# A change to a kernel

A Trainium2 kernel in raw Bass. Each change is traced through the code before it is run; then its result is given, and at the end why.

## The inputs

From the reference program:

~~~python
kernel_name = 'mk_conv_preact_d4_conv_nchw16_e4bbe3'
~~~

The reference program's inputs, by name, type and shape:

~~~text
x: float32 [16, 16, 256, 256]
L0_conv_weight: float32 [16, 16, 3, 3]
L1_conv_W1: float32 [4, 1, 3, 3]
L1_conv_b1: float32 [4]
L1_conv_Wred: float32 [1, 4, 1, 1]
L1_conv_bred: float32 [1]
L1_conv_Wspan: float32 [9, 1, 1, 1]
L1_conv_bspan: float32 [9]
L1_conv_W2: float32 [16, 64, 3, 3]
L1_conv_b2: float32 [16]
L1_conv_Weca: float32 [3]
L2_conv_w: float32 [16]
L2_conv_b: float32 [1]
~~~

## The kernel

This version passes the check below. Parts that the changes do not touch are left out, as marked.

~~~python
from contextlib import ExitStack
import concourse.bass as bass
from concourse import mybir
IMAGES, CHANNELS, SIDE = 16, 16, 256
FEATURES = 4
BLOCK = 8
BLOCKS = SIDE // BLOCK
HALF = BLOCKS // 2
PAD = SIDE + 2
PIXELS = SIDE * SIDE
PAIRS = BLOCKS // 2
P = 128
GROUPS = 4
ROW_N = CHANNELS * PAD
EULER = 2.718281828459045
XSLOTS = 2
WINDOW = 6
# ... lines 18 to 23 stand in the diff
def window_pairs(s):
    if s == 0:
# ... lines 26 to 35 left out
        for part in range(PARTS):
# ... lines 37 to 41 left out
PASSES, REST = pass_table()
def build(nc, x, consts, n_scr, out):
# ... lines 44 to 48 left out
    with ctx:
        def sb(name, shape):
            return ctx.enter_context(nc.sbuf_tensor(name, shape, f32))
        def sem(name):
            return ctx.enter_context(nc.semaphore(name))
        xt = sb("xt", [P, XSLOTS * BLOCKS, PAD])
        rt = sb("rt", [P, 4, 2, GROUPS * PAD])
        hs = sb("hs", [P, 2 * BLOCK * PAD])
        near_t = sb("near_t", [P, RING_T, PAD])
        near_b = sb("near_b", [P, RING_B + 2, PAD])
        ft = sb("ft", [P, GROUPS, 2, PAD])
        fb = sb("fb", [P, GROUPS, 2, SIDE])
        ti = sb("ti", [P, GROUPS, 2, SIDE])
# ... lines 62 to 71 stand in the diff
        wq = sb("wq", [P, 32])
        wab = sb("wab", [P, 2, 2, 3, 32])
        w2 = sb("w2", [P, 2, TAPS, 32])
        wl = sb("wl", [P, P])
        wls = sb("wls", [P, P])
        avg = sb("avg", [P, 5, P])
        ident = sb("ident", [P, P])
        bcol = sb("bcol", [P, 6])
        zero = sb("zero", [P, 129])
        expo = sb("expo", [P, 2])
        bnx, bn1, bn3 = (sb(n, [P, PAIRS, 6]) for n in ("bnx", "bn1", "bn3"))
        mvh, gsh, tvh = sb("mvh", [P, 2]), sb("gsh", [P, 4]), sb("tvh", [P, 4])
        mvt, gst, tvt = sb("mvt", [P, 2]), sb("gst", [P, 4]), sb("tvt", [P, 4])
        rs = [sb(f"rs{k}", [P, 2]) for k in range(4)]
        nb0 = sb("nb0", [P, 1])
        sv_new, sv = sb("sv_new", [P, 4]), sb("sv", [P, 4])
# ... lines 88 to 92 left out
        gate = sb("gate", [P, 1])
        ad = sb("ad", [P, 2])
        ab = sb("ab", [P, 2])
# ... lines 96 to 100 left out
        lim = sb("lim", [P, 4])
        inv = sb("inv", [P, 1])
        binv = sb("binv", [P, 1])
# ... lines 104 to 118 stand in the diff
        x_stats, x1_stats, x3_stats = sem("x_stats"), sem("x1_stats"), sem("x3_stats")
        stat_ready, group_ready, var_ready, rstd_ready = (
            [sem(f"{n}_{k}") for k in range(4)] for n in ("stat_ready", "group_ready", "var_ready", "rstd_ready"))
# ... lines 122 to 129 stand in the diff
        nt_loaded = [sem("near_t_even_loaded"), sem("near_t_odd_loaded")]
        nb_loaded = [sem("near_b_even_loaded"), sem("near_b_odd_loaded")]
        c_summed, c_used = sem("c_summed"), sem("c_used")
        pool_ready, logit_ready, glog_ready, gexp_ready = sem("pool_ready"), sem("logit_ready"), sem("glog_ready"), sem("gexp_ready")
        wl_ready, bias2_ready = sem("wl_ready"), sem("bias2_ready")
# ... lines 135 to 146 stand in the diff
        def windows(d):
            return range(2 * d, min(2 * d + 2, WINDOWS))
        def landed(bottom, t):
# ... lines 150 to 155 left out
        def loaded(t):
            return 16 * R_DMAS * sum(len(windows(v % STEPS)) for v in range(t % 2, t + 1, 2))
        def blocks(img, b, n):
            at = (img % XSLOTS) * BLOCKS + b
# ... lines 160 to 170 stand in the diff
            loads = [(w0[:, :, :], consts["w0"]), (w1[:, :, :], consts["w1"]), (wq[:, :], consts["wq"]),
                     (wab[:, :, :, :, :], consts["wab"]), (w2[:, :, :, :], consts["w2"]),
                     (wl[:, :], consts["wl"]), (avg[:, :, :], consts["avg"]), (ident[:, :], consts["ident"]),
                     (bcol[:, :], consts["bcol"])]
# ... lines 175 to 186 stand in the diff
                for dx in range(3):
                    up, down = 32 * dx, 32 * dx + 16
                    last, first, cols = xt[112:128, :, :], xt[0:16, :, :], slice(dx, dx + SIDE)
# ... lines 190 to 193 left out
                    for at, b, rows, src, n_blocks in parts:
                        sp.dma_start(halo[half][at:at + 16, b:b + n_blocks, :],
                                     rows[:, src:src + n_blocks, cols]).then_inc(halo_loaded[half], 16)
            def near_top(i, d):
                t = i * STEPS + d
                sp.wait_ge(ti_made, t + 1)
                for s in windows(d):
# ... lines 201 to 235 stand in the diff
            for row in (0, SIDE + 1):
                sp.dma_start(n_scr[row, :].rearrange("(p w) -> p w", w=129), zero[0:ROW_N // 129, :]).then_inc(borders_in, 16)
# ... lines 238 to 244 stand in the diff
            fills = [(zero[:, :], 0.0), (expo[:, :], -0.5), (euler[:, :], EULER), (ft[:, :, :, :], 0.0),
                     (near_t[:, :, :], 0.0), (near_b[:, :, :], 0.0)]
# ... lines 247 to 250 left out
            def rstd(img, k, src):
                pool.wait_ge(var_ready[k], img + 1)
                nc.gpsimd.tensor_tensor(rs[k][:, :], src[:, 2:4], expo[:, :], ALU.pow).then_inc(rstd_ready[k], 1)
# ... lines 254 to 266 stand in the diff
                for s in windows(d):
                    for slot, pair in window_pairs(s):
                        need(pool, c_summed, i * UNITS + ((pair - RING_B) // 4 + 1 if pair >= RING_B else 0))
# ... lines 270 to 302 stand in the diff
            pe.wait_ge(const_made, MADE)
            def group_stats(img, k, small, mv, mats):
                pe.wait_ge(stat_ready[k], img + 1)
                for m, mat in enumerate(mats):
                    last = nc.tensor.matmul(small[:, 2 * m:2 * m + 2], avg[:, mat, :], mv[:, :], start=True, stop=True)
# ... lines 308 to 315 stand in the diff
                kind = 0 if half == 0 else n == 1 and 2 or 1
                for g in range(GROUPS):
                    for a in range(2):
                        row = 32 * (2 * turn + a)
                        last = nc.tensor.matmul(psum[32 * g:32 * g + 32, a, 0:SIDE * n], w1[row:row + 30, kind, :],
# ... lines 321 to 378 left out
            def head_groups(n):
                if n is not None:
                    group_stats(n, 0, small_h, mvh, (0, 1))
            def head_bias(n):
                if n is not None:
                    pe.wait_ge(w0_ready, (n + 1) * 4)
                    for k in range(3):
                        nc.tensor.matmul(small_h[:, 8:9], w0s[:, k, :], gsh[:, 0:1], start=(k == 0), stop=False)
                    nc.tensor.matmul(small_h[:, 8:9], w0s[0:96, 3, :], gsh[0:96, 2:3], start=False, stop=True).then_inc(bias0_ready, 1)
            def tail_logit(t):
                pe.wait_ge(ti_made, (t + 1) * STEPS)
                pe.wait_ge(pool_ready, t + 1)
                nc.tensor.matmul(small_t[:, 0:1], avg[:, 4, :], pooled[:, 0:1], start=True, stop=True).then_inc(logit_ready, 1)
# ... lines 392 to 425 stand in the diff
                    pe.wait_ge(halo_loaded[0], (n + 1) * HALO_DMAS * 16)
                if q == 1:
                    pe.wait_ge(nb0_ready, n + 1)
# ... lines 429 to 431 left out
                at = (n % XSLOTS) * BLOCKS + 2 * q
                for k in range(3):
                    nc.tensor.matmul(psum[:, q % 2, :], w0s[:, k, :], xt[:, at:at + 2, k:k + SIDE], start=(k == 0), stop=False)
                b = 2 * q % HALF
                nc.tensor.matmul(psum[:, q % 2, :], w0s[0:96, 3, :], halo[2 * q // HALF][:, b:b + 2, :],
# ... lines 437 to 448 stand in the diff
                    if t is not None:
# ... lines 450 to 454 left out
                        if q == 3:
# ... lines 456 to 479 stand in the diff
            act.wait_ge(const_made, MADE)
            nc.scalar.preload_act_table_set("mish")
            def top(i, d, turn):
# ... lines 483 to 506 left out
            def output(i, u):
                act.wait_ge(c_summed, i * UNITS + u + 1)
                nc.scalar.activation(psum[:, 2 + u % 2, :], psum[:, 2 + u % 2, :], ACT.Mish, bias=bcol[:, 2:3],
                                     accum_out=msum[:, u:u + 1]).then_inc(c_used, 1)
            def outputs(i, passes):
                for u, k in passes:
# ... lines 513 to 570 stand in the diff
            V.memset(tvh[:, :], 1.0)
            V.memset(tvt[:, :], 1.0)
# ... lines 573 to 575 left out
            HEAD, TAIL = 0, 1
            def link(side, ins):
                linked[side] += 1
                ins.then_inc(chain[side], 1)
                dve.wait_ge(chain[side], linked[side])
# ... lines 581 to 584 left out
            def aggregate(side, img, done, bn, dst):
                dve.wait_ge(done, (img + 1) * PAIRS)
                link(side, V.bn_aggr(dst, bn[:, :, :].rearrange("p a b -> p (a b)")))
            def group_rstd(side, img, k, sets):
                small, gs, tv = ((small_h, gsh, tvh), (small_t, gst, tvt))[side]
                dve.wait_ge(group_ready[k], img + 1)
                link(side, V.tensor_copy(gs[:, 0:2 * sets], small[:, 0:2 * sets]))
                for s in range(sets):
                    last = V.scalar_tensor_tensor(out=tv[:, s:s + 1], in0=gs[:, 2 * s:2 * s + 1], scalar=gs[:, 2 * s:2 * s + 1],
                                                  in1=gs[:, 2 * s + 1:2 * s + 2], op0=ALU.mult, op1=ALU.subtract)
                link(side, last)
                V.tensor_scalar(tv[:, 2:2 + sets], tv[:, 0:sets], -1.0, 1e-5, ALU.mult, ALU.add).then_inc(var_ready[k], 1)
                dve.wait_ge(rstd_ready[k], img + 1)
            def inverted(i, d, part):
# ... lines 599 to 603 left out
                if part == 0:
# ... lines 605 to 607 left out
                    V.tensor_tensor(dst, src, qt[:, :, 0:n, :], ALU.mult).then_inc(ab_mult, 1)
                else:
# ... lines 610 to 616 stand in the diff
                V.scalar_tensor_tensor(out=mvh[:, 1:2], in0=mvh[:, 0:1], scalar=mvh[:, 0:1], in1=mvh[:, 1:2],
                                       op0=ALU.mult, op1=ALU.add).then_inc(stat_ready[0], 1)
            def head_weights(n):
                group_rstd(HEAD, n, 0, 2)
                for k in range(3):
                    V.tensor_scalar(w0s[:, k, :], w0[:, k, :], rs[0][:, 0:1], None, ALU.mult).then_inc(w0_ready, 1)
                V.tensor_scalar(w0s[:, 3, :], w0[:, 3, :], rs[0][:, 1:2], None, ALU.mult).then_inc(w0_ready, 1)
            def head_bias(n):
                dve.wait_ge(bias0_ready, n + 1)
                V.tensor_scalar(nb0[:, :], small_h[:, 8:9], -1.0, None, ALU.mult).then_inc(nb0_ready, 1)
# ... lines 627 to 630 left out
            def tail_gate(t):
                dve.wait_ge(logit_ready, t + 1)
                V.tensor_scalar(glog[:, :], small_t[:, 0:1], -1.0 / PIXELS, None, ALU.mult).then_inc(glog_ready, 1)
                dve.wait_ge(gexp_ready, t + 1)
# ... lines 635 to 667 stand in the diff
                V.tensor_reduce(mnmx[:, 1, k:k + 1], psum[:, 2 + k % 2, :], AX.X, ALU.min).then_inc(z_used, 1)
            def limits(t):
                dve.wait_ge(z_used, (t + 1) * PAIRS * 2)
# ... lines 671 to 682 left out
                link(TAIL, V.scalar_tensor_tensor(out=lim[:, 2:4], in0=lim[:, 0:2], scalar=0.1, in1=lim[:, 0:2],
                                                  op0=ALU.mult, op1=ALU.max))
# ... lines 685 to 699 stand in the diff
                    if t is not None:
# ... lines 701 to 704 left out
                        if q == 4:
# ... lines 706 to 772 stand in the diff
    w0 = np.zeros((P, 4, P), np.float32)
# ... lines 774 to 795 left out
        at = 32 * g
# ... lines 797 to 830 left out
    avg = np.zeros((P, 5, P), np.float32)
    wl = np.zeros((P, P), np.float32)
# ... lines 833 to 867 left out
    n_scr = nc.dram_tensor("normalised", [SIDE + 2, ROW_N], f32, kind="Internal").ap()
# ... lines 869 to 872 left out
~~~

## The check

Each version is built for the chip and then run in the instruction-level simulator with its race detector on. The run must end, and the outputs must be finite and agree with the reference within bounds. A version can fail by a data race, a semaphore race, a deadlock, NaN or inf, wrong values, a read of memory that it has not written, or a refusal by the build. The simulator fills memory that was never written with NaN and refuses most reads of bytes that still belong to an earlier tile. The race detector takes semaphore waits and drains, with what follows from them, as order. Queue order serves between TensorE's matmuls and transposes, except in the row-tile case below; on another engine it does not order a compute instruction's write after an earlier compute instruction's read, whatever the distance. It also counts as data races, when nothing orders them, two engines on one PSUM bank and 32-partition quadrant, reads included; two matmuls from different row tiles of one tiling mode into one bank and quadrant; and two Pool instructions in which different Q7 cores both read or both write the same 16 partitions, the cores being counted from each operand's start partition. A wait on an engine's compute instruction covers its earlier compute instructions. Most reads of SBUF or PSUM bytes last written under another tensor's name are refused, padding included.

## Change 1, to the kernel above

~~~diff
--- before.py
+++ after.py
@@ -18,6 +18,12 @@
 WINDOWS = 21
 STEPS = (WINDOWS + 1) // 2
 PARTS = 4
+Y_SLOTS = 4
+X_SEMS = 8
+N_SLOTS = 4
+N_PARTS = 8
+OUT_STEPS = {4: (0, 1, 2), 5: (3, 4, 5), 6: (6, 7)}
+X_STEPS = {7: range(0, 6), 8: range(6, 11), 9: range(11, 16)}
 RING_T, RING_B = 16, 18
 UNITS = 16
 TAPS = 6
@@ -62,10 +68,9 @@
         qt = sb("qt", [P, GROUPS, 2, SIDE])
         halo = [hs[0:96, 0:HALF * SIDE].rearrange("p (b w) -> p b w", w=SIDE),
                 rt[0:96, :, :, :].rearrange("p a h w -> p (a h w)")[:, 0:HALF * SIDE].rearrange("p (b w) -> p b w", w=SIDE)]
-        n_stage = hs[:, :].rearrange("p (a b w) -> p a b w", a=2, w=PAD)
-        yt = ti[:, :, :, :].rearrange("p g a w -> p (g a w)").rearrange("p (k w) -> p k w", w=512)
+        n_stage = hs[:, :].rearrange("p (a b w) -> p a b w", a=N_SLOTS, w=PAD)
+        yt = sb("yt", [P, Y_SLOTS, 512])
         junk = [hs[:, SIDE * k:SIDE * (k + 1)] for k in range(16)]
-        junk += [t[:, g, a, :] for t in (qt, fb) for g in range(GROUPS) for a in range(2)]
         w0 = sb("w0", [P, 4, P])
         w0s = sb("w0s", [P, 4, P])
         w1 = sb("w1", [P, 3, 32])
@@ -104,15 +109,14 @@
         cst = sb("cst", [P, 1])
         vs = sb("vs", [P, SIDE])
         acc = sb("acc", [P, 2 * SIDE])
-        half_sum = sb("half_sum", [P, SIDE])
         dots = sb("dots", [P, BLOCKS])
         osc = sb("osc", [P, BLOCKS])
         obi = sb("obi", [P, BLOCKS])
         gm3 = sb("gm3", [P, 4])
         psum = ctx.enter_context(nc.psum_tensor("psum", [P, 8, 512], f32))
-        small_h, small_t = psum[:, 1, :], psum[:, 5, :]
+        small_h, small_t, small_y = psum[:, 1, :], psum[:, 5, :], psum[:, 3, 256:]
         consts_in, borders_in, const_made = sem("consts_in"), sem("borders_in"), sem("const_made")
-        x_loaded = [sem("x_even_loaded"), sem("x_odd_loaded")]
+        x_loaded = [sem(f"x_{k}_loaded") for k in range(X_SEMS)]
         x_wrapped = sem("x_wrapped")
         halo_loaded = [sem("halo_top_loaded"), sem("halo_bottom_loaded")]
         chain = [sem("chain_head"), sem("chain_tail")]
@@ -122,8 +126,8 @@
         w0_ready, bias0_ready, nb0_ready = sem("w0_ready"), sem("bias0_ready"), sem("nb0_ready")
         l0_summed, l0_used = sem("l0_summed"), sem("l0_used")
         n_coef, n_made = sem("n_coef"), sem("n_made")
-        n_stored = [sem("n_stored_even"), sem("n_stored_odd")]
-        r_loaded = [sem(f"r_{k}_loaded") for k in range(2)]
+        n_stored = [sem(f"n_{k}_stored") for k in range(N_SLOTS)]
+        r_loaded = [[sem(f"r_{h}_{k}_loaded") for k in range(2)] for h in ("top", "bottom")]
         f_summed, ft_made, fb_made = sem("f_summed"), sem("ft_made"), sem("fb_made")
         q_summed, q_made = sem("q_summed"), sem("q_made")
         ab_summed, ab_mult, ti_made = sem("ab_summed"), sem("ab_mult"), sem("ti_made")
@@ -135,12 +139,12 @@
         z_summed, z_used = sem("z_summed"), sem("z_used")
         ext_ready, ext_turned, ext_wide, lim_ready = sem("ext_ready"), sem("ext_turned"), sem("ext_wide"), sem("lim_ready")
         coef2_ready, y_summed, y_used, y_added = sem("coef2_ready"), sem("y_summed"), sem("y_used"), sem("y_added")
-        x2_made, leaky_made = sem("x2_made"), sem("leaky_made")
+        gate_ready, x2_made, leaky_made = sem("gate_ready"), sem("x2_made"), sem("leaky_made")
         acc_added, means_read, vs_made = sem("acc_added"), sem("means_read"), sem("vs_made")
         swap_summed, coef3_ready, out_stored = sem("swap_summed"), sem("coef3_ready"), sem("out_stored")
         out_made = [sem("out_top_made"), sem("out_bottom_made")]
         MADE = 6
-        HALO_DMAS, OUT_DMAS, R_DMAS = 9, 8, 8
+        HALO_DMAS, OUT_DMAS, R_DMAS = 9, 8, 4
         def need(eng, on, value):
             if value > 0:
                 eng.wait_ge(on, value)
@@ -160,11 +164,16 @@
             return xt[:, at:at + n, 1:SIDE + 1]
         def following(i):
             return i + 1 if i + 1 < IMAGES else None
-        def phases(phase_a, phase_b):
-            phase_b(None, 0)
+        def before(i):
+            return i - 1 if i > 0 else None
+        def phases(features, middle, late):
+            middle(None, 0)
             for i in range(IMAGES):
-                phase_a(i, following(i))
-                phase_b(i, following(i))
+                features(before(i), i, following(i))
+                middle(i, following(i))
+            late(IMAGES - 1)
+        def y_pairs(d, part):
+            return range(8 * d + 2 * part, 8 * d + 2 * part + 2) if d < 2 else ()
         block = ctx.enter_context(nc.Block())
         @block.sync
         def _(sp):
@@ -175,12 +184,12 @@
             for dst, src in loads:
                 sp.dma_start(dst, src).then_inc(consts_in, 16)
             def load_x(n, k):
-                need(sp, x_loaded[k % 2], (n * (PAIRS // 2) + k // 2) * 32)
+                need(sp, x_loaded[k % X_SEMS], (n * (PAIRS // X_SEMS) + k // X_SEMS) * 32)
                 for b in (2 * k, 2 * k + 1):
                     src = x[n:n + 1, :, b * BLOCK:(b + 1) * BLOCK, :]
                     sp.dma_start(xt[:, (n % XSLOTS) * BLOCKS + b, 1:SIDE + 1],
                                  bass.AP(src.tensor, src.offset, [[SIDE, BLOCK], [PIXELS, CHANNELS], [1, SIDE]])
-                                 ).then_inc(x_loaded[k % 2], 16)
+                                 ).then_inc(x_loaded[k % X_SEMS], 16)
             def load_halo(n, half):
                 b0 = (n % XSLOTS) * BLOCKS + half * HALF
                 wrap = (n % XSLOTS) * BLOCKS + (1 - half) * (BLOCKS - 1)
@@ -201,35 +210,38 @@
                     for slot, pair in window_pairs(s):
                         need(sp, c_summed, i * UNITS + ((pair - RING_T) // 4 + 1 if pair >= RING_T else 0))
                         sp.dma_start(near_t[:, pair % RING_T, 1:SIDE + 1], ti[slot::4, :, s % 2, :]).then_inc(nt_loaded[t % 2], 16)
-            def phase_a(i, n):
+            def store_out(t, rows):
+                for half in range(2):
+                    sp.wait_ge(out_made[half], (t + 1) * HALF)
+                for r in rows:
+                    at = (t % XSLOTS) * BLOCKS
+                    sp.dma_start(out[t:t + 1, :, r:SIDE:BLOCK, :].rearrange("a c b w -> (a c) b w"),
+                                 xt[16 * r:16 * r + 16, at:at + BLOCKS, 1:SIDE + 1]).then_inc(out_stored, 16)
+            def features(t, i, n):
                 for d in range(STEPS + 1):
-                    if n is not None and d == 0:
-                        need(sp, out_stored, i * OUT_DMAS * 16)
-                    if n is not None and d < PAIRS // 2:
-                        load_x(n, 2 * d)
-                        load_x(n, 2 * d + 1)
                     if d > 0:
                         near_top(i, d - 1)
-                    if n is not None and d == PAIRS // 2 + 1:
+                    if t is not None and d in OUT_STEPS:
+                        store_out(t, OUT_STEPS[d])
+                    if n is not None and d in X_STEPS:
+                        need(sp, out_stored, i * OUT_DMAS * 16)
+                        for k in X_STEPS[d]:
+                            load_x(n, k)
+                    if n is not None and d == STEPS:
                         sp.wait_ge(x_wrapped, (n + 1) * 2)
                         load_halo(n, 0)
                 if n is not None:
                     sp.wait_ge(f_summed, (i + 1) * STEPS * 4)
                     load_halo(n, 1)
-            def phase_b(t, n):
-                if n is not None:
-                    for k in range(4):
-                        sp.wait_ge(n_made, n * 6 + (2, 4, 5, 6)[k])
-                        sp.dma_start(n_scr[8 * BLOCK * k + 1:8 * BLOCK * (k + 1) + 1, :]
+            def middle(t, n):
+                if n is not None:
+                    for k in range(N_PARTS):
+                        sp.wait_ge(n_made, n * (N_PARTS + N_SLOTS) + (2 * k + 2 if k < N_SLOTS else N_SLOTS + k + 1))
+                        sp.dma_start(n_scr[4 * BLOCK * k + 1:4 * BLOCK * (k + 1) + 1, :]
                                      .rearrange("(b r) (c w) -> (r c) b w", r=BLOCK, c=CHANNELS),
-                                     n_stage[:, k % 2, 0:8, :]).then_inc(n_stored[k % 2], 16)
-                if t is not None:
-                    for half in range(2):
-                        sp.wait_ge(out_made[half], (t + 1) * HALF)
-                    for r in range(BLOCK):
-                        at = (t % XSLOTS) * BLOCKS
-                        sp.dma_start(out[t:t + 1, :, r:SIDE:BLOCK, :].rearrange("a c b w -> (a c) b w"),
-                                     xt[16 * r:16 * r + 16, at:at + BLOCKS, 1:SIDE + 1]).then_inc(out_stored, 16)
+                                     n_stage[:, k % N_SLOTS, :, :]).then_inc(n_stored[k % N_SLOTS], 16)
+            def late(t):
+                store_out(t, range(OUT_DMAS))
             for k in range(PAIRS):
                 load_x(0, k)
             sp.wait_ge(const_made, MADE)
@@ -238,7 +250,7 @@
             sp.wait_ge(x_wrapped, 2)
             load_halo(0, 0)
             load_halo(0, 1)
-            phases(phase_a, phase_b)
+            phases(features, middle, late)
             sp.wait_ge(out_stored, IMAGES * OUT_DMAS * 16)
         @block.gpsimd
         def _(pool):
@@ -254,13 +266,13 @@
             def load_r(i, d):
                 t = i * STEPS + d
                 need(pool, f_summed, 4 * (t - 1))
-                for s in windows(d):
-                    for half in range(2):
+                for half in (1, 0):
+                    for s in windows(d):
                         for g in range(GROUPS):
                             src = n_scr[half * (SIDE // 2) + WINDOW * s:half * (SIDE // 2) + WINDOW * s + 10, g * GROUPS * PAD:]
                             pool.dma_start(rt[32 * g:32 * g + 30, 2 * (t % 2) + s % 2, half, 0:GROUPS * PAD - 2],
                                            bass.AP(src.tensor, src.offset, [[ROW_N, 10], [1, 3], [1, GROUPS * PAD - 2]])
-                                           ).then_inc(r_loaded[t % 2], 16)
+                                           ).then_inc(r_loaded[half][t % 2], 16)
             def near_bottom(i, d):
                 t = i * STEPS + d
                 pool.wait_ge(fb_made, 2 * t + 2)
@@ -270,33 +282,41 @@
                         kept = {0: [RING_B], 1: [1, RING_B + 1]}.get(pair, [pair % RING_B])
                         for at in kept:
                             pool.dma_start(near_b[:, at, 1:SIDE + 1], fb[slot::4, :, s % 2, :]).then_inc(nb_loaded[t % 2], 16)
-            def phase_a(i, n):
-                for half in range(2):
-                    pool.wait_ge(n_stored[half], (i + 1) * 32)
+            def add_up(t, k):
+                if k == 0:
+                    nc.gpsimd.memset(acc[:, :], 0.0).then_inc(acc_added, 1)
+                pool.wait_ge(acc_added, t * (PAIRS + 1) + k + 1)
+                pool.wait_ge(y_added, t * PAIRS + k + 1)
+                nc.gpsimd.tensor_tensor(acc[:, :].rearrange("p (b w) -> p b w", w=SIDE), acc[:, :].rearrange("p (b w) -> p b w", w=SIDE),
+                                        blocks(t, 2 * k, 2), ALU.add).then_inc(acc_added, 1)
+            def features(t, i, n):
+                for k in range(N_SLOTS):
+                    pool.wait_ge(n_stored[k], (i + 1) * 16 * N_PARTS // N_SLOTS)
                 load_r(i, 0)
                 for d in range(STEPS):
                     if d + 1 < STEPS:
                         load_r(i, d + 1)
+                    if t is not None and d < 3:
+                        for k in (range(0, 6), range(6, 13), range(13, 16))[d]:
+                            add_up(t, k)
+                        if d == 2:
+                            rstd(t, 3, tvt)
                     near_bottom(i, d)
                 if n is not None:
                     rstd(n, 0, tvh)
-            def phase_b(t, n):
+            def middle(t, n):
                 if t is not None:
                     pool.wait_ge(glog_ready, t + 1)
                     nc.gpsimd.tensor_tensor(gexp[:, :], euler[:, :], glog[:, :], ALU.pow).then_inc(gexp_ready, 1)
                     rstd(t, 2, tvt)
                 if n is not None:
                     rstd(n, 1, tvh)
-                if t is not None:
-                    nc.gpsimd.memset(acc[:, :], 0.0).then_inc(acc_added, 1)
-                    for k in range(PAIRS):
-                        pool.wait_ge(acc_added, t * (PAIRS + 1) + k + 1)
-                        pool.wait_ge(y_added, t * PAIRS + k + 1)
-                        nc.gpsimd.tensor_tensor(acc[:, :].rearrange("p (b w) -> p b w", w=SIDE), acc[:, :].rearrange("p (b w) -> p b w", w=SIDE),
-                                                blocks(t, 2 * k, 2), ALU.add).then_inc(acc_added, 1)
-                    rstd(t, 3, tvt)
+            def late(t):
+                for k in range(PAIRS):
+                    add_up(t, k)
+                rstd(t, 3, tvt)
             rstd(0, 0, tvh)
-            phases(phase_a, phase_b)
+            phases(features, middle, late)
         @block.tensor
         def _(pe):
             pe.wait_ge(consts_in, 144)
@@ -308,8 +328,8 @@
                 last.then_inc(group_ready[k], 1)
             def conv1(i, d, half, turn):
                 t = i * STEPS + d
-                if half == 1 and turn == 0:
-                    pe.wait_ge(r_loaded[t % 2], loaded(t))
+                if turn == 0:
+                    pe.wait_ge(r_loaded[half][t % 2], loaded(t))
                 need(pe, ft_made, 2 * t + (turn if half == 0 else 0))
                 need(pe, fb_made, 2 * t + (2 if half == 0 else turn))
                 n = len(windows(d))
@@ -392,34 +412,49 @@
             def tail_bias(t):
                 pe.wait_ge(wl_ready, (t + 1) * 2)
                 nc.tensor.matmul(small_t[:, 4:5], wl[:, :], ab[:, 1:2], start=True, stop=True).then_inc(bias2_ready, 1)
-            def second(i, d, part):
+            def second(t, i, d, part):
+                if t is not None:
+                    for k in y_pairs(d, part):
+                        layer2(t, k, 1)
+                    if d == 2 and part == 0:
+                        pe.wait_ge(y_used, (t + 1) * PAIRS)
+                    if d == 2 and part == 1:
+                        groups_y(t)
+                    if d == 2 and part == 2:
+                        swap(t)
+                    if d == 3 and part == 0:
+                        pe.wait_ge(vs_made, t + 1)
                 for u, k in PASSES[d, part]:
                     conv2(i, u, k)
-            def phase_a(i, n):
-                if i > 0:
-                    pe.wait_ge(vs_made, i)
-                    pe.wait_ge(y_used, i * PAIRS)
+            def groups_y(t):
+                group_stats(t, 3, small_y, mvt, (0, 2))
+            def swap(t):
+                pe.wait_ge(means_read, t + 1)
+                pe.wait_ge(acc_added, (t + 1) * (PAIRS + 1))
+                nc.tensor.matmul(psum[:, 3, 0:SIDE], avg[:, 3, :], acc[:, 0:SIDE], start=True, stop=False)
+                nc.tensor.matmul(psum[:, 3, 0:SIDE], avg[:, 3, :], acc[:, SIDE:2 * SIDE], start=False, stop=True).then_inc(swap_summed, 1)
+            def features(t, i, n):
+                if t is not None:
+                    pe.wait_ge(coef2_ready, t + 1)
                 for d in range(STEPS + 1):
                     if d > 0:
                         spans(i, d - 1, 0)
                     if d < STEPS:
                         conv1(i, d, 1, 0)
-                    second(i, d, 0)
+                    second(t, i, d, 0)
                     if d < STEPS:
                         conv1(i, d, 1, 1)
-                    second(i, d, 1)
+                    second(t, i, d, 1)
                     if d > 0:
                         spans(i, d - 1, 1)
                     if d < STEPS:
                         conv1(i, d, 0, 0)
-                    second(i, d, 2)
+                    second(t, i, d, 2)
                     if d < STEPS:
                         reduce(i, d)
                         conv1(i, d, 0, 1)
-                    second(i, d, 3)
-                    if d == STEPS - 1:
-                        pe.wait_ge(ft_made, (i + 1) * STEPS * 2)
-                        head_groups(n)
+                    second(t, i, d, 3)
+                head_groups(n)
                 head_bias(n)
             def layer0(n, q):
                 if q == 0:
@@ -437,12 +472,13 @@
                                  start=False, stop=True).then_inc(l0_summed, 1)
             def layer2(t, k, again):
                 if not again:
+                    pe.wait_ge(x2_made, t * PAIRS + k + 1)
                     need(pe, z_used, (t * PAIRS + k - 1) * 2)
                 else:
                     need(pe, y_used, t * PAIRS + k - 1)
                 nc.tensor.matmul(psum[:, 2 + k % 2, :], wls[:, :], blocks(t, 2 * k, 2),
                                  start=True, stop=True).then_inc((z_summed, y_summed)[again], 1)
-            def phase_b(t, n):
+            def middle(t, n):
                 for q in range(PAIRS):
                     if n is not None:
                         layer0(n, q)
@@ -456,24 +492,29 @@
                             group_stats(t, 2, small_t, mvt, (0,))
                         if q == 5:
                             tail_bias(t)
-                        if 6 <= q < 14:
-                            layer2(t, 2 * (q - 6), 0)
-                            layer2(t, 2 * (q - 6) + 1, 0)
+                        if q >= 6:
+                            layer2(t, q - 6, 0)
+                if t is not None:
+                    layer2(t, 10, 0)
+                    layer2(t, 11, 0)
                 if n is not None:
                     group_stats(n, 1, small_h, mvh, (0,))
                 if t is not None:
+                    for k in range(12, PAIRS):
+                        layer2(t, k, 0)
                     pe.wait_ge(ext_ready, t + 1)
                     nc.tensor.transpose(small_t[0:2, 8:8 + P], ext[:, :], ident[:, :]).then_inc(ext_turned, 1)
                     pe.wait_ge(ext_wide, t + 1)
                     nc.tensor.matmul(small_t[:, 0:2], ext_r[:, :], ident[0:2, 0:2], start=True, stop=True).then_inc(lim_ready, 1)
-                    for k in range(PAIRS):
-                        layer2(t, k, 1)
-                    group_stats(t, 3, small_t, mvt, (0, 2))
-                    pe.wait_ge(acc_added, (t + 1) * (PAIRS + 1))
-                    nc.tensor.matmul(psum[:, 6, :], avg[:, 3, :], acc[:, :], start=True, stop=True).then_inc(swap_summed, 1)
+            def late(t):
+                for k in range(PAIRS):
+                    layer2(t, k, 1)
+                pe.wait_ge(y_used, (t + 1) * PAIRS)
+                groups_y(t)
+                swap(t)
             head_groups(0)
             head_bias(0)
-            phases(phase_a, phase_b)
+            phases(features, middle, late)
         @block.scalar
         def _(act):
             act.wait_ge(consts_in, 144)
@@ -513,58 +554,71 @@
                     if k == TAPS - 1:
                         output(i, u)
             def wrap(n):
-                for u in range(2):
-                    act.wait_ge(x_loaded[u], (n + 1) * (PAIRS // 2) * 32)
+                for u in range(X_SEMS):
+                    act.wait_ge(x_loaded[u], (n + 1) * (PAIRS // X_SEMS) * 32)
                 at = (n % XSLOTS) * BLOCKS
                 b = slice(at, at + BLOCKS)
                 nc.scalar.activation(xt[:, b, 0:1], xt[:, b, SIDE:SIDE + 1], ACT.Copy).then_inc(x_wrapped, 1)
                 nc.scalar.activation(xt[:, b, SIDE + 1:SIDE + 2], xt[:, b, 1:2], ACT.Copy).then_inc(x_wrapped, 1)
-            def phase_a(i, n):
+            def y_evicted(t, k):
+                if k == 0:
+                    act.wait_ge(coef2_ready, t + 1)
+                act.wait_ge(y_summed, t * PAIRS + k + 1)
+                need(act, y_added, t * PAIRS + k + 1 - Y_SLOTS)
+                nc.scalar.activation(yt[:, k % Y_SLOTS, :], psum[:, 2 + k % 2, :],
+                                     ACT.Identity, scale=inv[:, :], bias=binv[:, :]).then_inc(y_used, 1)
+            def out_half(t):
+                act.wait_ge(coef3_ready, t + 1)
+                for b in range(HALF, BLOCKS):
+                    nc.scalar.activation(blocks(t, b, 1), blocks(t, b, 1), ACT.Identity,
+                                         scale=osc[:, b:b + 1], bias=obi[:, b:b + 1]).then_inc(out_made[1], 1)
+            def second(t, i, d, part):
+                if t is not None:
+                    for k in y_pairs(d, part):
+                        y_evicted(t, k)
+                    if d == 4 and part == 0:
+                        out_half(t)
+                outputs(i, PASSES[d, part])
+            def features(t, i, n):
                 for d in range(STEPS + 1):
                     if d < STEPS:
                         bottom(i, d, 0)
-                    outputs(i, PASSES[d, 0])
+                    second(t, i, d, 0)
                     if d < STEPS:
                         bottom(i, d, 1)
-                    outputs(i, PASSES[d, 1])
+                    second(t, i, d, 1)
                     if d < STEPS:
                         top(i, d, 0)
-                    outputs(i, PASSES[d, 2])
+                    second(t, i, d, 2)
                     if d < STEPS:
                         reduced(i, d)
                         top(i, d, 1)
-                    outputs(i, PASSES[d, 3])
-                    if n is not None and d == PAIRS // 2 + 1:
+                    second(t, i, d, 3)
+                    if n is not None and d == STEPS - 1:
                         wrap(n)
-            def phase_b(t, n):
+            def middle(t, n):
                 if t is not None:
                     outputs(t, REST)
+                    act.wait_ge(gate_ready, t + 1)
+                    for k in range(PAIRS):
+                        nc.scalar.activation(blocks(t, 2 * k, 2), blocks(t, 2 * k, 2),
+                                             ACT.Identity, scale=ad[:, 0:1], bias=ad[:, 1:2]).then_inc(x2_made, 1)
                 if n is not None:
                     act.wait_ge(n_coef, n + 1)
-                    for k in range(4):
-                        if k >= 2:
-                            act.wait_ge(n_stored[k % 2], n * 32 + 16)
+                    for k in range(N_PARTS):
+                        if k >= N_SLOTS:
+                            act.wait_ge(n_stored[k % N_SLOTS], (n * (N_PARTS // N_SLOTS) + k // N_SLOTS) * 16)
                         else:
-                            nc.scalar.activation(n_stage[:, k, 0:8, 0:PAD:PAD - 1], zero[:, 0:16].rearrange("p (b w) -> p b w", w=2),
+                            nc.scalar.activation(n_stage[:, k, :, 0:PAD:PAD - 1], zero[:, 0:8].rearrange("p (b w) -> p b w", w=2),
                                                  ACT.Copy).then_inc(n_made, 1)
-                        nc.scalar.activation(n_stage[:, k % 2, 0:8, 1:SIDE + 1], blocks(n, 8 * k, 8),
+                        nc.scalar.activation(n_stage[:, k % N_SLOTS, :, 1:SIDE + 1], blocks(n, 4 * k, 4),
                                              ACT.Identity, scale=sv_new[:, 2:3], bias=sv_new[:, 3:4]).then_inc(n_made, 1)
-                if t is not None:
-                    act.wait_ge(coef2_ready, t + 1)
-                    for k in range(PAIRS):
-                        act.wait_ge(y_summed, t * PAIRS + k + 1)
-                        if k >= 4:
-                            act.wait_ge(y_added, t * PAIRS + k - 3)
-                        nc.scalar.activation(yt[:, k % 4, :], psum[:, 2 + k % 2, :],
-                                             ACT.Identity, scale=inv[:, :], bias=binv[:, :]).then_inc(y_used, 1)
-                        nc.scalar.activation(blocks(t, 2 * k, 2), blocks(t, 2 * k, 2),
-                                             ACT.Identity, scale=ad[:, 0:1], bias=cst[:, :]).then_inc(x2_made, 1)
-                    act.wait_ge(coef3_ready, t + 1)
-                    for b in range(HALF, BLOCKS):
-                        nc.scalar.activation(blocks(t, b, 1), blocks(t, b, 1), ACT.Identity,
-                                             scale=osc[:, b:b + 1], bias=obi[:, b:b + 1]).then_inc(out_made[1], 1)
+            def late(t):
+                for k in range(PAIRS):
+                    y_evicted(t, k)
+                out_half(t)
             wrap(0)
-            phases(phase_a, phase_b)
+            phases(features, middle, late)
         @block.vector
         def _(dve):
             V = nc.vector
@@ -610,7 +664,7 @@
                     dve.wait_ge(ab_mult, t + 1)
                     V.tensor_tensor(dst, src, dst, ALU.add).then_inc(ti_made, 1)
             def x_moments(n, k):
-                dve.wait_ge(x_loaded[k % 2], (n * (PAIRS // 2) + k // 2 + 1) * 32)
+                dve.wait_ge(x_loaded[k % X_SEMS], (n * (PAIRS // X_SEMS) + k // X_SEMS + 1) * 32)
                 V.bn_stats(bnx[:, k, :], blocks(n, 2 * k, 2)).then_inc(x_stats, 1)
             def head_moments(n):
                 aggregate(HEAD, n, x_stats, bnx, mvh[:, :])
@@ -635,33 +689,19 @@
                 link(TAIL, V.tensor_scalar(gate[:, :], gexp[:, :], 1.0, None, ALU.add))
                 link(TAIL, V.reciprocal(gate[:, :], gate[:, :]))
                 V.tensor_scalar(ad[:, 0:1], gate[:, :], sv[:, 2:3], 1.0, ALU.mult, ALU.add)
-                link(TAIL, V.tensor_scalar(ad[:, 1:2], gate[:, :], sv[:, 3:4], None, ALU.mult))
+                V.tensor_scalar(ad[:, 1:2], gate[:, :], sv[:, 3:4], None, ALU.mult).then_inc(gate_ready, 1)
+                dve.wait_ge(gate_ready, t + 1)
                 V.tensor_scalar(mvt[:, 0:1], sv[:, 0:1], ad[:, 0:1], ad[:, 1:2], ALU.mult, ALU.add)
                 link(TAIL, V.tensor_scalar(mvt[:, 1:2], sv[:, 1:2], ad[:, 0:1], ad[:, 0:1], ALU.mult, ALU.mult))
                 V.scalar_tensor_tensor(out=mvt[:, 1:2], in0=mvt[:, 0:1], scalar=mvt[:, 0:1], in1=mvt[:, 1:2],
                                        op0=ALU.mult, op1=ALU.add).then_inc(stat_ready[2], 1)
             def tail_weights(t):
                 group_rstd(TAIL, t, 2, 1)
-                link(TAIL, V.tensor_scalar(ab[:, 0:1], rs[2][:, 0:1], ad[:, 0:1], None, ALU.mult))
-                V.tensor_scalar(ab[:, 1:2], ad[:, 1:2], gst[:, 0:1], rs[2][:, 0:1], ALU.subtract, ALU.mult).then_inc(wl_ready, 1)
-                V.tensor_scalar(wls[:, :], wl[:, :], ab[:, 0:1], None, ALU.mult).then_inc(wl_ready, 1)
+                V.tensor_scalar(ab[:, 1:2], gst[:, 0:1], -1.0, rs[2][:, 0:1], ALU.mult, ALU.mult).then_inc(wl_ready, 1)
+                V.tensor_scalar(wls[:, :], wl[:, :], rs[2][:, 0:1], None, ALU.mult).then_inc(wl_ready, 1)
             def tail_bias(t):
                 dve.wait_ge(bias2_ready, t + 1)
                 link(TAIL, V.tensor_scalar(nb2[:, :], small_t[:, 4:5], bcol[:, 1:2], None, ALU.add))
-            def phase_a(i, n):
-                for d in range(STEPS + 1):
-                    for part in range(2):
-                        if d > 0:
-                            inverted(i, d - 1, part)
-                        if n is not None and 1 <= d <= PAIRS // 2:
-                            x_moments(n, 2 * (d - 1) + part)
-                    if n is not None:
-                        if d == PAIRS // 2 + 1:
-                            head_moments(n)
-                        if d == STEPS - 1:
-                            head_weights(n)
-                if n is not None:
-                    head_bias(n)
             def z_extremes(t, k):
                 dve.wait_ge(z_summed, t * PAIRS + k + 1)
                 V.tensor_reduce(mnmx[:, 0, k:k + 1], psum[:, 2 + k % 2, :], AX.X, ALU.max).then_inc(z_used, 1)
@@ -685,15 +725,99 @@
                 link(TAIL, V.tensor_scalar(inv[:, :], lim[:, 2:3], lim[:, 3:4], 1e-8, ALU.subtract, ALU.add))
                 link(TAIL, V.reciprocal(inv[:, :], inv[:, :]))
                 V.tensor_scalar(binv[:, :], nb2[:, :], inv[:, :], None, ALU.mult)
-                link(TAIL, V.tensor_scalar(cst[:, :], lim[:, 3:4], inv[:, :], -1.0, ALU.mult, ALU.mult))
-                V.tensor_scalar(cst[:, :], cst[:, :], ad[:, 1:2], None, ALU.add).then_inc(coef2_ready, 1)
-            def phase_b(t, n):
+                V.tensor_scalar(cst[:, :], lim[:, 3:4], inv[:, :], -1.0, ALU.mult, ALU.mult).then_inc(coef2_ready, 1)
+            def y_added_up(t, k):
+                if k == 0:
+                    dve.wait_ge(coef2_ready, t + 1)
+                if k < PAIRS:
+                    dve.wait_ge(y_used, t * PAIRS + k + 1)
+                    y = yt[:, k % Y_SLOTS, :]
+                    V.scalar_tensor_tensor(out=y, in0=y, scalar=0.1, in1=y, op0=ALU.mult, op1=ALU.max).then_inc(leaky_made, 1)
+                if k > 0:
+                    dve.wait_ge(y_added, t * PAIRS + k)
+                    V.bn_stats(bn3[:, k - 1, :], blocks(t, 2 * (k - 1), 2)).then_inc(x3_stats, 1)
+                if k < PAIRS:
+                    dve.wait_ge(leaky_made, t * PAIRS + k + 1)
+                    V.scalar_tensor_tensor(out=blocks(t, 2 * k, 2), in0=y.rearrange("p (b w) -> p b w", w=SIDE), scalar=cst[:, :],
+                                           in1=blocks(t, 2 * k, 2), op0=ALU.add, op1=ALU.add).then_inc(y_added, 1)
+            def y_moments(t):
+                aggregate(TAIL, t, x3_stats, bn3, mvt[:, :])
+                V.scalar_tensor_tensor(out=mvt[:, 1:2], in0=mvt[:, 0:1], scalar=mvt[:, 0:1], in1=mvt[:, 1:2],
+                                       op0=ALU.mult, op1=ALU.add).then_inc(stat_ready[3], 1)
+            def y_groups(t):
+                dve.wait_ge(group_ready[3], t + 1)
+                link(TAIL, V.tensor_copy(gst[:, 0:4], small_y[:, 0:4]))
+                link(TAIL, V.scalar_tensor_tensor(out=tvt[:, 0:1], in0=gst[:, 0:1], scalar=gst[:, 0:1],
+                                                  in1=gst[:, 1:2], op0=ALU.mult, op1=ALU.subtract))
+                V.tensor_scalar(tvt[:, 2:3], tvt[:, 0:1], -1.0, 1e-5, ALU.mult, ALU.add).then_inc(var_ready[3], 1)
+                V.tensor_scalar(gm3[:, 0:1], gst[:, 0:1], -1.0, None, ALU.mult)
+                V.tensor_scalar(gm3[:, 1:2], gst[:, 2:3], -float(SIDE), None, ALU.mult).then_inc(means_read, 1)
+                dve.wait_ge(means_read, t + 1)
+            def y_sums(t):
+                dve.wait_ge(rstd_ready[3], t + 1)
+                link(TAIL, V.tensor_scalar(gm3[:, 2:3], gm3[:, 0:1], rs[3][:, 0:1], None, ALU.mult))
+                dve.wait_ge(swap_summed, t + 1)
+                V.tensor_scalar(vs[:, :], psum[:, 3, 0:SIDE], gm3[:, 1:2], None, ALU.add).then_inc(vs_made, 1)
+                dve.wait_ge(vs_made, t + 1)
+            def y_dots(t, half):
+                for b in range(HALF):
+                    at = HALF * half + b
+                    last = V.scalar_tensor_tensor(out=junk[b].rearrange("p (b w) -> p b w", b=1), in0=blocks(t, at, 1), scalar=gm3[:, 0:1],
+                                                  in1=vs[:, :].rearrange("p (b w) -> p b w", b=1), op0=ALU.add, op1=ALU.mult,
+                                                  accum_out=dots[:, at:at + 1])
+                link(TAIL, last)
+            def y_gates(t):
+                link(TAIL, V.tensor_scalar(dots[:, :], dots[:, :], 0.0, None, ALU.is_gt))
+                V.tensor_scalar(osc[:, :], dots[:, :], rs[3][:, 0:1], 1.0, ALU.mult, ALU.add)
+                V.tensor_scalar(obi[:, :], dots[:, :], gm3[:, 2:3], None, ALU.mult).then_inc(coef3_ready, 1)
+                dve.wait_ge(coef3_ready, t + 1)
+            def out_half(t):
+                for b in range(HALF):
+                    V.tensor_scalar(blocks(t, b, 1), blocks(t, b, 1), osc[:, b:b + 1], obi[:, b:b + 1],
+                                    ALU.mult, ALU.add).then_inc(out_made[0], 1)
+            def features(t, i, n):
+                for d in range(STEPS + 1):
+                    if d > 0:
+                        inverted(i, d - 1, 0)
+                    if t is not None:
+                        for part in range(2):
+                            for k in y_pairs(d, part):
+                                y_added_up(t, k)
+                        if d == 2:
+                            y_added_up(t, PAIRS)
+                            y_moments(t)
+                            y_groups(t)
+                        if d == 3:
+                            if i is not None:
+                                for k in range(N_SLOTS):
+                                    dve.wait_ge(n_stored[k], (i + 1) * 16 * N_PARTS // N_SLOTS)
+                            y_dots(t, 0)
+                    if d > 0:
+                        inverted(i, d - 1, 1)
+                    if t is not None:
+                        for part in range(2, 4):
+                            for k in y_pairs(d, part):
+                                y_added_up(t, k)
+                        if d == 2:
+                            y_sums(t)
+                        if d == 3:
+                            y_dots(t, 1)
+                            y_gates(t)
+                            out_half(t)
+                    if n is not None:
+                        for k in X_STEPS.get(d - 1, ()):
+                            x_moments(n, k)
+                        if d == STEPS - 1:
+                            head_moments(n)
+                if n is not None:
+                    head_weights(n)
+                    head_bias(n)
+            def middle(t, n):
                 for q in range(PAIRS):
                     if n is not None:
                         dve.wait_ge(l0_summed, n * PAIRS + q + 1)
                         if q == 0:
                             dve.wait_ge(halo_loaded[1], (n + 1) * HALO_DMAS * 16)
-                            dve.wait_ge(nb0_ready, n + 1)
                         V.scalar_tensor_tensor(out=blocks(n, 2 * q, 2), in0=psum[:, q % 2, :].rearrange("p (b w) -> p b w", w=SIDE),
                                                scalar=nb0[:, :], in1=blocks(n, 2 * q, 2),
                                                op0=ALU.add, op1=ALU.add).then_inc(l0_used, 1)
@@ -706,67 +830,42 @@
                             tail_weights(t)
                         if q == 5:
                             tail_bias(t)
-                        if 6 <= q < 14:
-                            z_extremes(t, 2 * (q - 6))
-                            z_extremes(t, 2 * (q - 6) + 1)
+                        if q >= 6:
+                            z_extremes(t, q - 6)
                     if n is not None:
                         dve.wait_ge(l0_used, n * PAIRS + q + 1)
                         V.bn_stats(bn1[:, q, :], blocks(n, 2 * q, 2)).then_inc(x1_stats, 1)
                 if n is not None:
                     aggregate(HEAD, n, x1_stats, bn1, sv_new[:, 0:2])
                     second_moment(1, sv_new, mvh)
+                if t is not None:
+                    z_extremes(t, 10)
+                    z_extremes(t, 11)
+                if n is not None:
                     group_rstd(HEAD, n, 1, 1)
                     V.tensor_copy(sv_new[:, 2:3], rs[1][:, 0:1])
                     V.scalar_tensor_tensor(out=sv_new[:, 3:4], in0=gsh[:, 0:1], scalar=-1.0, in1=rs[1][:, 0:1],
                                            op0=ALU.mult, op1=ALU.mult).then_inc(n_coef, 1)
                 if t is not None:
+                    for k in range(12, PAIRS):
+                        z_extremes(t, k)
                     limits(t)
-                    for k in range(PAIRS + 1):
-                        if k < PAIRS:
-                            dve.wait_ge(y_used, t * PAIRS + k + 1)
-                            y = yt[:, k % 4, :]
-                            V.scalar_tensor_tensor(out=y, in0=y, scalar=0.1, in1=y, op0=ALU.mult, op1=ALU.max).then_inc(leaky_made, 1)
-                        if k > 0:
-                            dve.wait_ge(y_added, t * PAIRS + k)
-                            V.bn_stats(bn3[:, k - 1, :], blocks(t, 2 * (k - 1), 2)).then_inc(x3_stats, 1)
-                        if k < PAIRS:
-                            dve.wait_ge(x2_made, t * PAIRS + k + 1)
-                            dve.wait_ge(leaky_made, t * PAIRS + k + 1)
-                            V.tensor_tensor(blocks(t, 2 * k, 2), blocks(t, 2 * k, 2),
-                                            y.rearrange("p (b w) -> p b w", w=SIDE), ALU.add).then_inc(y_added, 1)
-                    aggregate(TAIL, t, x3_stats, bn3, mvt[:, :])
-                    V.scalar_tensor_tensor(out=mvt[:, 1:2], in0=mvt[:, 0:1], scalar=mvt[:, 0:1], in1=mvt[:, 1:2],
-                                           op0=ALU.mult, op1=ALU.add).then_inc(stat_ready[3], 1)
-                    group_rstd(TAIL, t, 3, 1)
-                    V.tensor_scalar(gm3[:, 0:1], gst[:, 0:1], -1.0, None, ALU.mult)
-                    link(TAIL, V.tensor_scalar(gm3[:, 1:2], small_t[:, 2:3], -float(SIDE), None, ALU.mult))
-                    V.tensor_scalar(gm3[:, 2:3], gm3[:, 0:1], rs[3][:, 0:1], None, ALU.mult).then_inc(means_read, 1)
-                    dve.wait_ge(swap_summed, t + 1)
-                    link(TAIL, V.tensor_copy(half_sum[:, :], psum[:, 6, 0:SIDE]))
-                    V.scalar_tensor_tensor(out=vs[:, :], in0=psum[:, 6, SIDE:2 * SIDE], scalar=gm3[:, 1:2], in1=half_sum[:, :],
-                                           op0=ALU.add, op1=ALU.add).then_inc(vs_made, 1)
-                    dve.wait_ge(vs_made, t + 1)
-                    if n is not None:
-                        for half in range(2):
-                            dve.wait_ge(n_stored[half], (n + 1) * 32)
-                    for b in range(BLOCKS):
-                        last = V.scalar_tensor_tensor(out=junk[b].rearrange("p (b w) -> p b w", b=1), in0=blocks(t, b, 1), scalar=gm3[:, 0:1],
-                                                      in1=vs[:, :].rearrange("p (b w) -> p b w", b=1), op0=ALU.add, op1=ALU.mult,
-                                                      accum_out=dots[:, b:b + 1])
-                    link(TAIL, last)
-                    link(TAIL, V.tensor_scalar(dots[:, :], dots[:, :], 0.0, None, ALU.is_gt))
-                    V.tensor_scalar(osc[:, :], dots[:, :], rs[3][:, 0:1], 1.0, ALU.mult, ALU.add)
-                    V.tensor_scalar(obi[:, :], dots[:, :], gm3[:, 2:3], None, ALU.mult).then_inc(coef3_ready, 1)
-                    dve.wait_ge(coef3_ready, t + 1)
-                    for b in range(HALF):
-                        V.tensor_scalar(blocks(t, b, 1), blocks(t, b, 1), osc[:, b:b + 1], obi[:, b:b + 1],
-                                        ALU.mult, ALU.add).then_inc(out_made[0], 1)
+            def late(t):
+                for k in range(PAIRS + 1):
+                    y_added_up(t, k)
+                y_moments(t)
+                y_groups(t)
+                y_sums(t)
+                y_dots(t, 0)
+                y_dots(t, 1)
+                y_gates(t)
+                out_half(t)
             for k in range(PAIRS):
                 x_moments(0, k)
             head_moments(0)
             head_weights(0)
             head_bias(0)
-            phases(phase_a, phase_b)
+            phases(features, middle, late)
 def _weights(L0, W1, b1, Wred, bred, Wspan, bspan, W2, b2, Weca, w, b):
     import numpy as np
     c = {}
~~~

### Trace

1. The hunks, in the diff's order.
- Constants: `Y_SLOTS`, `X_SEMS`, `N_SLOTS`, `N_PARTS`, `OUT_STEPS`, `X_STEPS`.
- Buffers: `n_stage` becomes four slots of `hs`; `yt` gets its own tensor instead of lying in `ti`; `junk` keeps 16 slices of `hs`; `half_sum` goes; `small_y` is PSUM bank 3 from column 256.
- Semaphores: 8 for x, 4 for n stores, 4 for r loads, plus `gate_ready`; `R_DMAS` 8 to 4.
- Sync: x loads move to d=7..9, output stores to d=4..6, n stores become 8 parts.
- Pool: r loads go half by half; `add_up` moves into features d=0..2.
- PE: second `layer2`, `groups_y` and `swap` move into features (banks 2 and 3); `head_groups` moves behind the loop and loses its `ft_made` wait.
- ACT: x2 is computed in the middle; `y_evicted`, `out_half` and `wrap` move.
- DVE: the tail is split into functions; `wls` loses the gate; the `nb0_ready` wait at q==0 goes.

2. n staging. Are the counts right? ACT emits border and part for k=0..3 (2, 4, 6, 8), then k=4 at 9 up to k=7 at 12. Sync waits 2k+2, then `N_SLOTS + k + 1`: 9..12, plus 12n. Slot reuse for k=4 waits `n_stored[0]` at (2n+1)*16. The border operand is [P,4,2] on both sides, and 4*4*258 = 4128 is the size of `hs`. The counts agree.

3. x semaphores. Pair k uses semaphore k%8, 32 per pair, two pairs per image. The load of k=8 waits (2n+1)*32; `x_moments` for k=8 waits (2n+2)*32; `wrap` waits (n+1)*64 on all eight. No later pair's increments on a semaphore can start before the earlier pair's are complete. Slot reuse: image i+1 takes the slot of t=i-1, and sync waits `out_stored` at i*128, the 8 stores of each image through t. Closed.

4. r loads. Each half and parity receives 4 DMAs per window, and `loaded` uses `R_DMAS` 4. A load of step t+2 waits `f_summed` at 4(t+1), so step t was consumed. `conv1` now waits at turn 0 of each half. Closed.

5. Banks 2 and 3 in features. Pairs 0..7 run in d=0 and 8..15 in d=1. PE first waits `coef2_ready`, which follows DVE's last z read. Each pair waits `y_used` for the pair two back. At d=2 PE waits all `y_used`, then `groups_y` writes bank 3. `swap` waits `means_read`, after DVE's copy of `small_y`; `vs_made` is waited at d=3 before conv2. Whether a conv2 pass lies before d=3 is in the `pass_table` lines left out.

6. Can the new order deadlock? Pool at d=1 issues `load_r(i,2)` before adds 6..12, so PE's d=2 input does not wait on those adds. Add 12 needs layer2 pair 12, at PE d=1 part 2, whose conv1 inputs are loaded already. At d=2, DVE's `y_groups` needs `group_ready[3]` from PE part 1, before `spans(i,1,1)`; DVE calls `inverted(i,1,1)` only afterwards. `swap` needs pool's 16 adds, which depend on finished `y_added` values. DVE's `y_sums` then gets `swap_summed` and `rstd_ready[3]`. ACT's `out_half` at d=4 needs the DVE gates of d=3. No cycle appears.

7. yt and x2. ACT waits `y_added` at 16t+k-3 before reusing a slot, so the slot's old pair is consumed. `layer2` waits `x2_made`; DVE met those writes through `z_summed`. `cst` and the scaled leaky value give the same sum as before, and `wls` scaled by rstd alone fits because its input is already x2. DVE's `out_half` overwrites blocks after `swap_summed`, which follows pool's reads. Closed.

8. `junk` in `hs`. DVE waits `n_stored` for image i at d=3 before writing. The next halo load waits `x_wrapped`, incremented by ACT at d=10, after its d=4 wait on `coef3_ready`, which follows the dots. The two halves reuse the same slices with `link(TAIL, last)` between. Closed.

9. `head_groups` without `ft_made`. Conv1 fills banks 0 and 1, and ACT's last `top` reads them. `head_groups` writes bank 1 after `spans(i,10,·)`; the spans waits are among the lines left out. `wab`'s three shifts and ft's padded shape suggest that spans reads `ft`, which would require `ft_made`. That is an inference, so no fault is claimed here.

10. Space. The large tensors with `yt` come to: xt 66048, rt 33024, hs 16512, near_t 16512, near_b 20640, ft 8256, fb, ti and qt 24576, yt 8192, which is 193760. Weights through `ident` add 11776, giving 205536; bn sets 1152, `zero` 516, vs and acc 3072, dots, osc and obi 384 make 210660. About 2.2 KB remain under about 208 KiB for small columns, part of whose allocations are left out. Removing `half_sum` recovers 1 KiB. The exact total cannot be formed, but the small columns printed fit.

11. The removed `dve.wait_ge(nb0_ready, n + 1)`. The write is on DVE in `head_bias`: `V.tensor_scalar(nb0[:, :], small_h[:, 8:9], -1.0, ...).then_inc(nb0_ready, 1)`. The read is DVE's first op of `middle`, `scalar=nb0[:, :]` for q=0. Does another wait carry the order? At q=0 DVE waits `l0_summed` at 16n+1 and `halo_loaded[1]`.
PE's `layer0(n, 0)` shows only a wait on `halo_loaded[0]`; the `nb0_ready` wait stands under `if q == 1:`, to protect bank 1. So `l0_summed` for q=0 may be reached before `nb0` is written. Sync's `load_halo(n, 1)` waits `f_summed`, or `x_wrapped` for image 0, and neither follows `nb0`. Lines 429 to 431 are left out, but a wait there for q=0 on the same semaphore would make the q==1 wait redundant.

12. Does DVE's queue order suffice? The Trainium skill, VectorE page, says the DRAIN does not make a same-engine read-after-write safe: a [P,1] statistic used as the next op's per-partition scalar is read stale unless a semaphore or an intervening DVE op separates them. Here the two are consecutive DVE instructions with exactly that shape. Elsewhere the code links every such pair (`link`, `dve.wait_ge(means_read, t + 1)`, `dve.wait_ge(gate_ready, t + 1)`). The detector takes waits and drains as order, so the nb0 pair is unordered, first in `middle(None, 0)`.

13. Weighing. Counts, slots, new waits and the cross-engine schedule hold as printed. The certain fault is the `nb0` write and its read as a scalar, met at the first layer0 pair of image 0, before any features code runs. The conv2 pass table, the ft order and space rest on lines left out and come later or are less likely. The forecast is a data race on `nb0`.

Verdict before the run: it fails with a data race (chance of passing: 14 in 100).

### Result

The version failed with a data race.

~~~text
RaceCondition: Single-core race (core 0)
READ(nb0) without proper synchronization with prior op WRITE(nb0) which is DVE instruction #29, but this READ is only synchronized with DVE instructions through #28.
Prior Instruction I-53760 : DVE TensorScalarPtr wait:S[bias0_ready]>=1 out=[dt.float32@nb0_set:[[1, 128], [1, 1]]] in=[dt.float32@psum_set+520:[[4096, 128], [1, 1]], -1] op0=AluOpType.mult reverse0=False op1=AluOpType.bypass reverse1=False apply_transpose=False is_tensor_scalar_addr=False is_scalar_tensor_tensor=False is_tensor_tensor_scan=False negate_second_output=False  update:S[nb0_ready]++1
Current Instruction I-53763 : DVE TensorScalarPtr wait:S[halo_bottom_loaded]>=144 out=[dt.float32@xt_set+1:[[16512, 128], [258, 2], [1, 256]]] in=[dt.float32@psum_set:[[4096, 128], [1, 512]], dt.float32@nb0_set:[[1, 128], [1, 1]], dt.float32@xt_set+1:[[16512, 128], [258, 2], [1, 256]]] op0=AluOpType.add reverse0=False op1=AluOpType.add reverse1=False apply_transpose=False is_tensor_scalar_addr=False is_scalar_tensor_tensor=True is_tensor_tensor_scan=False negate_second_output=False  update:S[l0_used]++1
~~~

## Trying a fix

Steps 11 and 12 of the trace found this fault: the WRITE is instruction #29, I-53760 in DVE's `head_bias`; the READ is I-53763, the q == 0 operation of `middle`, covered only through #28. The removed `nb0_ready` wait has to return there, ahead of that read.

~~~diff
--- before.py
+++ after.py
@@ -819,4 +819,5 @@
                         if q == 0:
                             dve.wait_ge(halo_loaded[1], (n + 1) * HALO_DMAS * 16)
+                            dve.wait_ge(nb0_ready, n + 1)
                         V.scalar_tensor_tensor(out=blocks(n, 2 * q, 2), in0=psum[:, q % 2, :].rearrange("p (b w) -> p b w", w=SIDE),
                                                scalar=nb0[:, :], in1=blocks(n, 2 * q, 2),
~~~

`nb0_ready` rises once per image, on the write itself, so a wait for n + 1 before q == 0 orders the scalar read. It cannot deadlock: `head_bias` precedes `middle` on DVE. No space is added. The other printed DVE scalars have a link or wait. What weighs against it is a hidden second fault, as the pass table, `spans` and the bank choice of `conv1` stand in left-out lines. Chance of passing: 80 in 100.

The patched version passed the check.

The pass confirms that DVE's own wait orders the scalar read after its writer, the order that the message found missing. This is a cure. It gives up one line of the change, the deletion; PE may still start pair 0 before `nb0` is written, because its printed wait stays under `if q == 1:`. One remark before the run is wrong: the bank choice of `conv1` is printed, since its matmul writes `psum[32 * g:32 * g + 32, a, 0:SIDE * n]` with `a` in `range(2)`, which is banks 0 and 1. The patched version was not run on a chip.

## Why change 1 failed

The check's terms give the rule: a read needs a wait or a drain, or what follows from one, that covers its writer, and on DVE queue order alone does not count. Before the change, `dve.wait_ge(nb0_ready, n + 1)` at q == 0 was that wait. Of those that remain, `l0_summed` comes from PE, whose `head_bias` waited only for `w0_ready`, the write before.

On trn2 the VectorE page of the Trainium skill reports stale [P,1] scalars in consecutive DVE operations with no semaphore. Here the waits for PE and the halo add time without giving order, so a stale read on a chip is possible but not settled.

The trace in hindsight. Steps 11 and 12 decided it, and both hold: the first finds that no printed wait carries `nb0_ready` to pair 0, the second that DVE's queue does not replace it.

Steps 5, 9, 10 and part of 11 (lines 429 to 431) rested on left-out lines; the message bears out the inference in step 11. The patched version keeps everything else of the change, so its pass settles, for the simulator, the doubts over `pass_table`, over `head_groups` without `ft_made` and over space, and the deadlock question of step 6. The run thus showed no second fault behind the first.

To carry over. When a rewrite deletes a wait of an engine other than TensorE on its own semaphore, check every later conflicting access to the bytes that the counted instructions, or the engine's earlier compute instructions that the wait also covered, read or wrote, not only a [P,1] scalar read by the next operation, and whether any wait or drain left truly covers the instruction in conflict rather than only earlier ones.
